# A change to a kernel

A Trainium2 kernel in raw Bass. Each change is traced through the code before it is run; then its result is given, and at the end why.

## The inputs

From the reference program:

~~~python
kernel_name = 'mk_recurrent_d2_jaxref_r8_f7e1cc'
~~~

The reference program's inputs, by name, type and shape:

~~~text
L0_attn_x: float32 [4, 256, 256]
L0_attn_Wq: float32 [256, 256]
L0_attn_Wk: float32 [256, 256]
L0_attn_Wv: float32 [256, 256]
L0_attn_Wo: float32 [256, 256]
L0_ffn_router_weight: float32 [16, 256]
L0_ffn_router_bias: float32 [16]
L0_ffn_gate_up_proj: float32 [16, 256, 512]
L0_ffn_gate_up_proj_bias: float32 [16, 512]
L0_ffn_down_proj: float32 [16, 256, 256]
L0_ffn_down_proj_bias: float32 [16, 256]
L1_attn_Wqk: float32 [256, 256]
L1_attn_bqk: float32 [256]
L1_attn_Wv: float32 [256, 256]
L1_attn_bv: float32 [256]
L1_attn_Wu: float32 [256, 256]
L1_attn_bu: float32 [256]
L1_attn_Wo: float32 [256, 256]
L1_attn_bo: float32 [256]
L1_attn_ln_g: float32 [256]
L1_attn_ln_b: float32 [256]
L1_ffn_router_w: float32 [256, 32]
L1_ffn_w_gate: float32 [32, 256, 96]
L1_ffn_w_up: float32 [32, 256, 96]
L1_ffn_w_down: float32 [32, 96, 256]
L1_ffn_ws_gate: float32 [256, 512]
L1_ffn_ws_up: float32 [256, 512]
L1_ffn_ws_down: float32 [512, 256]
~~~

## The kernel

This version passes the check below. Parts that the changes do not touch are left out, as marked.

~~~python
import concourse.bass as bass
from concourse import mybir
from contextlib import ExitStack
P = 128
D = 256
KD = D // P
TOK = 1024
NTT = TOK // P
TOPK = 4
HEADS, DH = 16, 16
BATCH, SEQ = 4, 256
HALF = 8
MASKED = 1.0e30
E0, F0 = 16, 256
E1, F1 = 32, 96
SH = 512
LIMIT, ALPHA = 7.0, 1.702
EPS = 1e-5
PARTS = 2.0 ** 15
HALF_ROWS = P // 2
# ... lines 21 to 23 left out
NT0, NT1 = tiles_needed(E0, P), tiles_needed(E1, HALF_ROWS)
C_ID, C_IOTA, C_TOK, C_MASK, C_TRI, C_BD, C_PMOD, C_PART, C_HALF, C_END = (0, 128, 256, 264, 520, 648, 776, 777, 778, 779)
# ... lines 26 to 39 left out
    for w, scale in ((0, -np.float32(DH) ** -0.5), (1, np.float32(1.0))):
# ... lines 41 to 46 left out
def build_program(nc, x, consts, wqkv0, wo0, wr0, rb0, gub0, dnb0, gu0, dn0,
# ... lines 48 to 51 left out
    with ctx:
# ... lines 53 to 57 left out
        ys_dram = [nc.dram_tensor(f"sorted_rows{n}", (nt * P, D), f32, kind="Internal").ap()
                   for n, nt in ((0, NT0), (1, NT1))]
        cst = sb("cst", [P, C_END])
        ident = cst[:, C_ID:C_ID + P]
# ... lines 62 to 73 left out
        big = sb("experts", [P, E0 * KD * 2 * F0 + E0 * KD * D])
# ... lines 75 to 77 left out
        gw = big[:, 0:4 * KD * 2 * F0].rearrange("p (s n) -> p s n", s=4)
        gu1_sb, dn1_sb = big[:, 0:GU1], big[0:F1, GU0:]
# ... lines 80 to 88 left out
        wo0_sb = sb("wo0", [P, KD, D])
# ... lines 90 to 92 left out
        bias_bf = sb("bias_bf", [P, 2 * F0 + D], bf16)
        gub_bf, dnb_bf = bias_bf[0:96, 0:2 * F0], bias_bf[:, 2 * F0:]
        xr = sb("xr", [P, NTT, D])
        xn = sb("xn", [P, NTT, D])
        att = sb("att", [P, 8192])
        til = sb("til", [P, 5120])
# ... lines 99 to 102 left out
        heads_qk = [big[:, at:at + 4096].rearrange("p (w q t) -> p w q t", w=2, q=4) for at in (4096, 8192)]
# ... lines 104 to 107 left out
        kvb = til[:, 0:512].rearrange("p (s g n) -> p s g n", s=2, g=2)
        xnT1 = att[:, 6144:8192].rearrange("p (k t) -> p k t", k=KD)
        rows1 = att[:, 0:6144].rearrange("p (w t n) -> p w t n", w=3, t=NTT)
        q1T = xn[:, :, :].rearrange("p t n -> p (t n)").rearrange("p (g t) -> p g t", g=2)
        xg = til[:, 0:1024].rearrange("p (s n) -> p s n", s=4)
        xgT = til[:, 1024:1536].rearrange("p (s k t) -> p s k t", s=2, k=KD)
        gbuf = til[:, 1536:2048].rearrange("p (s n) -> p s n", s=2)
        ubuf = til[:, 2048:2560].rearrange("p (s n) -> p s n", s=2)
# ... lines 116 to 123 stand in the diff
        shg = big[:, 6144:10240].rearrange("p (h m t) -> p h m t", h=2, m=4)
        shs = til[:, 2048:3072].rearrange("p (s t) -> p s t", s=2)
        a1T = til[:, 3072:3584].rearrange("p (s k t) -> p s k t", s=2, k=KD)
        fbuf = til[:, 3584:4096].rearrange("p (s n) -> p s n", s=2)
        fsig = til[:, 512:1536].rearrange("p (s n) -> p s n", s=4)
# ... lines 129 to 132 left out
        bmat = til[:, 2048:3072].bitcast(fp16).rearrange("p (i h n j) -> p i h n j", i=NTT, h=2, j=2)
        eqt = til[:, 3072:4096].bitcast(fp16).rearrange("p (i h n j) -> p i h n j", i=NTT, h=2, j=2)
# ... lines 135 to 137 left out
        ftanh, fsil, oTs = (rou[:, at:at + 512].rearrange("p (t n) -> p t n", t=2) for at in (2048, 2560, 3072))
# ... lines 139 to 144 left out
        wt_full, wt_rest = (rou[:, at:at + P].rearrange("p (t e) -> p t e", t=NTT) for at in (1024, 1152))
# ... lines 146 to 169 left out
        texi = sb("texi", [P, P], i32)
        selc = sb("selc", [96, NT0], bf16)
        bcol = sb("bcol", [P, 4, NT0])
# ... lines 173 to 175 left out
        wtile = sb("wtile", [P, NT1])
# ... lines 177 to 185 left out
        ps = ctx.enter_context(nc.psum_tensor("ps", [P, 8, 512], f32))
# ... lines 187 to 200 left out
        class Layer:
            def __init__(self, n):
# ... lines 203 to 208 left out
                self.xn_stored = sem(f"xn_stored{n}")
                self.xT_done = sem(f"xnT_done{n}")
# ... lines 211 to 216 left out
                self.wide_read = sem(f"wide_read{n}")
# ... lines 218 to 223 left out
                self.lists = sem(f"lists_owners_weights{n}")
                self.xg_full = [sem(f"gathered{n}_{j}") for j in range(4)]
                self.xgT_done = sem(f"gathered_turned{n}")
                self.xgT_ready = sem(f"xgT_ready{n}")
                self.gu_done = sem(f"gate_up_done{n}")
                if n == 0:
                    self.w_full = [sem(f"gate_up_weights_{j}") for j in range(4)]
                    self.bcol_done = sem("bias_columns_picked")
                    self.g_ready = sem("gate_ready")
                    self.u_ready = sem("up_ready")
                else:
                    self.gu_copied = sem("second_gate_up_copied")
                    self.dn_copied = sem("second_down_copied")
                    self.hT_done = sem("hidden_turned")
                    self.hT_ready = sem("hT_ready")
                self.sig_ready = sem(f"sigmoid_ready{n}")
                if n == 0:
                    self.h1_ready = sem("half_gated")
                self.h_ready = sem(f"hidden_ready{n}")
                self.y_done = sem(f"down_done{n}")
                self.y_ready = sem(f"weighted_ready{n}")
# ... lines 245 to 270 left out
            if v > 0:
                eng.wait_ge(s, v)
        def run_steps(total, body, stages):
            for u in range(min(lag for lag, _, _ in stages), total + max(lag for lag, _, _ in stages)):
                for lag, every, work in stages:
# ... lines 276 to 287 stand in the diff
            return (2, 3, 4, 4)[p] if s.n else (2, 3, 6, 7)[p]
        def pairs(s, i):
            return wbs[i][:, 0:12 * s.NT].rearrange("p (h n j) -> p h n j", h=2, j=2)
        def narrow_bank(s, i):
            return 5 + i % 2 if s.n else 4 + i % 2
        MIXED = (("up", 0), ("up", 1), ("keys", 0), ("up", 2), ("keys", 1), ("queries", 0), ("up", 3), ("keys", 2),
                 ("queries", 1), ("up", 4), ("keys", 3), ("queries", 2), ("up", 5), ("queries", 3))
# ... lines 295 to 303 left out
        def _(sp):
# ... lines 305 to 322 left out
            def store_xn(s):
                for i in range(NTT):
                    sp.wait_ge(s.xn_ready, i + 1)
                    sp.dma_start(xn_dram[s.n][i * P:(i + 1) * P, :], xn[:, i, :]).then_inc(s.xn_stored, 16)
            now = [sp.alloc_register(f"weights_of{j}") for j in range(4)]
# ... lines 328 to 330 left out
            def tile_weight(t):
                if t == 0:
                    sp.wait_ge(L[0].lists, 2)
# ... lines 334 to 336 left out
                if t >= 4:
                    sp.wait_ge(L[0].gu_done, t - 3)
                sp.dma_start(gw[:, t % 4, :], gu0[:, bass.ds(e, 1), :].rearrange("p o n -> p (o n)")).then_inc(L[0].w_full[t % 4], 16)
            def store_tiles(s):
                rows = ys_dram[s.n].rearrange("(t p) d -> t p d", p=P)
                def store(t, j):
                    sp.wait_ge(s.y_ready, t + 1)
                    sp.dma_start(rows[t], ybuf[:, j, :]).then_inc(s.y_stored[j], 16)
# ... lines 345 to 359 left out
            sp.wait_ge(L[0].gu_done, 1)
            sp.dma_start(wo0_sb[:, :, :], wo0).then_inc(s_small1, 16)
# ... lines 362 to 367 left out
            sp.wait_ge(L[0].y_done, NT0)
            def gate_up_columns(c):
                e = slice(c * 4, c * 4 + 4)
                sp.dma_start(gu1_sb.rearrange("p (e n) -> p e n", e=E1)[:, e, :], gu1[:, e, :]).then_inc(s_w1, 16)
            def down_rows(c):
                e = slice(c * 4, c * 4 + 4)
                sp.dma_start(dn1_sb.rearrange("p (e n) -> p e n", e=E1)[:, e, :], dn1[:, e, :]).then_inc(s_w1, 16)
# ... lines 375 to 397 left out
        def _(po):
# ... lines 399 to 429 left out
            def rotate(i):
                at = slice(i % 2 * P, (i % 2 + 1) * P)
# ... lines 432 to 440 left out
            def gate_row(i):
# ... lines 442 to 445 left out
                po.tensor_tensor(shift1[i // 4][:, i % 4, :], u1r[:, i, :], lnb_sb[:, :], ALU.mult).then_inc(s_rows, 1)
                po.wait_ge(s_rows, 2 * i + 1)
                po.tensor_tensor(u1r[:, i, :], u1r[:, i, :], lng_sb, ALU.mult).then_inc(s_rows, 1)
# ... lines 449 to 455 left out
            def gather_back(s):
                po.wait_ge(s.wexp_out, 2 + BATCH)
                for b in range(BATCH):
                    for r in range(2):
                        for half, rows in ((0, fsum), (1, fsum2)):
                            for i in (2 * b, 2 * b + 1):
                                k = 2 * r + half
                                ge(po, s_four[i % 2 * 2 + half], 32 * b + 16 * r)
                                po.indirect_dma_start(rows[:, i, :], None, ys_dram[s.n],
                                                      bass.IndirectOffsetOnAxis(ap=slotu[s.n][:, i * TOPK + k:i * TOPK + k + 1], axis=0),
                                                      compute_op=ALU.add if r or half else ALU.bypass).then_inc(s_four[i % 2 * 2 + half], 16)
            def tiles_stored(s):
                for j in range(4):
                    po.wait_ge(s.y_stored[j], 16 * ((s.NT - j + 3) // 4))
            link(po.memset(bias_f[:, :], 0.0))
            po.wait_ge(s_cst, 16)
            po.tensor_scalar(iota_m[:, :, :], iota.unsqueeze(2).broadcast_to([P, P, 2]), -63.5, None, ALU.add).then_inc(s_tab, 1)
            po.tensor_scalar(iota_t[:, :, :], iota[:, 0:P // 2].unsqueeze(2).broadcast_to([P, P // 2, 2]), float(P), None, ALU.mult).then_inc(s_tab, 1)
# ... lines 474 to 490 left out
        def _(ac):
            ac.wait_ge(s_dve, 1)
            ac.activation(rstd[:, 0:1], ones_e[:, 0:1], ACT.Sqrt)
            def turned(s, i):
                ac.wait_ge(s.xT_done, i + 1)
                ac.activation(s.xnT[:, :, i * P:(i + 1) * P],
                              ps[:, i % 2, 0:D].rearrange("p (k t) -> p k t", k=KD), ACT.Copy).then_inc(s.xnT_ready, 1)
            def narrow(s, i):
                ac.wait_ge(s.nar_done, i + 1)
                to = v_rows[:, i, :] if s.n == 0 else u1r[:, i, :]
                ac.activation(to, ps[:, narrow_bank(s, i), 0:D], ACT.Copy).then_inc(s.nar_read, 1)
            def wide(s, i):
                ac.wait_ge(s.wide_done, i + 1)
                if s.n == 0:
                    ac.activation(qkT[:, i // 4, i % 4 // 2, i % 2, :], ps[:, 4 + i % 4, :], ACT.Copy).then_inc(s.wide_read, 1)
                else:
                    ac.activation(rows1[:, 0:2, i, :], ps[:, 4 + i % 4, :].rearrange("p (w n) -> p w n", w=2), ACT.Copy)\
                      .then_inc(s.wide_read, 1)
# ... lines 509 to 511 left out
            def turn_and_project(s):
                if s.n == 0:
                    for i in range(NTT):
# ... lines 515 to 518 left out
                        ac.dma_start(xn_dram[0][i * P:(i + 1) * P, :], xn[:, i, :]).then_inc(s.xn_stored, 16)
# ... lines 520 to 532 left out
                for upto in columns:
                    for i in upto:
                        ac.wait_ge(s.eq_ready, i + 1)
                        ac.activation(bmat[:, i, :, 0:s.NT, :], eqt[:, i, :, 0:s.NT, :], ACT.Copy, scale=tokid[:, i:i + 1]).then_inc(s.b_ready, 1)
# ... lines 537 to 542 left out
                ac.activation(ahead[:, :], ones_e[:, 0:1], (ACT.Sigmoid, ACT.Silu)[s.n])
                for i in range(copied, NTT - 1):
                    wide(s, i)
            def value_columns(i):
                if i % 4 == 0:
                    ac.wait_ge(s_vst, (2, 8)[i // 4])
                ac.activation(vst[:, i, :, 0:DH], v_rows[:, i, :].rearrange("p (h d) -> p h d", d=DH), ACT.Copy).then_inc(s_vst, 1)
            def tiles(s):
                def turn(t, j):
                    ac.wait_ge(s.xgT_done, t + 1)
                    if t >= 2:
# ... lines 554 to 577 stand in the diff
                    if s.n == 0 and t == NT0 - 3:
                        ac.activation(ahead[:, :], ones_e[:, 0:1], ACT.Exp)
                def place_heads(t, j):
                    if 15 <= t < 26 or 27 <= t < 38:
                        half, k = t // 27, t - (15, 27)[t // 27]
                        if k == 0:
# ... lines 584 to 586 left out
                def bias_rows(t, j):
                    if t == 14:
                        ac.wait_ge(s.rank_done, 4 + NTT)
                        ac.activation(wt_turned, ps[:, 4, :].bitcast(bf16), ACT.Copy).then_inc(s.wexp_out, 1)
                    if t in (17, 19, 21, 23):
                        b = (t - 17) // 2
                        ac.wait_ge(s.rank_done, 5 + NTT + b)
                        ac.activation(fsum2[:, 2 * b:2 * b + 2, :], ps[:, 5 - b % 2, :].rearrange("p (t n) -> p t n", t=2), ACT.Copy)\
                          .then_inc(s.wexp_out, 1)
                def row_silu(i, j):
                    ac.wait_ge(s_z, i * 3 + 3)
                    vu = rows1[:, 1:3, i, :]
                    ac.activation(vu, vu, ACT.Silu).then_inc(s_e, 1)
                if s.n == 1:
                    ac.wait_ge(s.xn_stored, 16 * NTT)
                def last_wide(t, j):
                    if t == 0:
                        wide(s, NTT - 1)
# ... lines 605 to 611 stand in the diff
                def work(p, j):
                    h = 2 * p + half
                    ac.wait_ge(s_mx, h * 2 + 2)
                    for tt, cols in ((0, slice(0, P)), (1, slice(P, 3 * P))):
                        ins = ac.activation(pr[h % len(pr)][:, cols], pr[h % len(pr)][:, cols], ACT.Exp,
                                            bias=mxs[:, h % len(pr), tt:tt + 1], scale=-1.0)
                    ins.then_inc(s_exp, 1)
                return work
            def probs_turned_act(p, j):
# ... lines 621 to 623 left out
                ac.activation(prT[2 * p % 8 + 1], ps[:, 5, 0:3 * P], ACT.Copy).then_inc(s_pTa, 1)
            def attended(n, j):
# ... lines 626 to 628 left out
                ac.activation(otb[:, n % 2 * SEQ:(n % 2 + 1) * SEQ], ps[:, 6, n % 2 * SEQ:(n % 2 + 1) * SEQ], ACT.Copy).then_inc(s_otr, 1)
            def turned0(n, j):
                ac.wait_ge(s_oT, n + 1)
                ac.activation(oTs[:, n % 2, :], ps[:, 7, 0:SEQ], ACT.Copy).then_inc(s_oTr, 1)
            def gate_tanh(b, j):
                ac.wait_ge(s_sum, b + 1)
                ac.activation(ftanh, fsum[:, 2 * b:2 * b + 2, :], ACT.Tanh, scale=0.5).then_inc(s_fe, 1)
            def turned_rows(*tiles):
                return lambda n, j: [turned(L[1], i) for i in tiles]
# ... lines 638 to 646 left out
            def shared(n):
# ... lines 648 to 650 left out
                ac.activation(shs[:, n % 2, :], ps[:, n % 2, :], ACT.Silu).then_inc(s_shsig, 1)
# ... lines 652 to 671 left out
            for i in range(NTT):
# ... lines 673 to 680 left out
                ac.activation(fsig[:, i % 4, :], f1r[:, i, :], ACT.Silu).then_inc(L[1].fsig_ready, 1)
        @block.tensor
        def _(pe):
            now = [pe.alloc_register(f"expert_now{j}") for j in range(4)]
            before = [pe.alloc_register(f"expert_before{j}") for j in range(4)]
            def turn(s, i):
# ... lines 687 to 691 left out
                mm.then_inc(s.xT_done, 1)
# ... lines 693 to 711 left out
            def wide(s, i, parts=range(KD)):
# ... lines 713 to 718 left out
                else:
                    pe.wait_ge(s.wide_read, i - 3)
# ... lines 721 to 744 left out
            def place_weights(s, i):
                if i == 0:
                    pe.wait_ge(s.wide_read, NTT)
# ... lines 748 to 752 left out
            def tile_experts(s):
                pe.wait_ge(s.ab_ready, NTT + 1)
                pe.matmul(ps[:, 3, 384:384 + P], texcol[:, :].broadcast_to([P, P]), ident, start=True, stop=True).then_inc(s.rank_done, 1)
# ... lines 756 to 823 left out
            def tiles(s):
                pe.wait_ge(s.lists, 2)
                if s.n == 1:
                    pe.wait_ge(s_w1, 256)
                    pe.wait_ge(s_tab1, 80)
                gu, dn = gu1_sb, (dn0_sb, dn1_sb)[s.n]
                def experts(g, j):
                    if g > 0:
# ... lines 832 to 837 stand in the diff
                        pe.wait_ge(s.xgT_ready, t - 1)
                    for k in range(KD):
                        mm = pe.transpose(ps[:, j % 2, k * P:(k + 1) * P], xg[:, j, k * P:(k + 1) * P], ident)
# ... lines 841 to 896 stand in the diff
                        pe.wait_ge(s.ab_ready, 2 * NTT + 2)
                        for i in range(NTT):
                            mm = pe.transpose(ps[:, 4, :].bitcast(bf16)[:, i * P:(i + 1) * P], wt_parts[:, i, :, :, :].rearrange("p g u e -> p (g u e)"), ident_bf)
                        mm.then_inc(s.rank_done, 1)
                    if t in (17, 19, 21, 23):
                        b = (t - 17) // 2
                        if b == 0:
                            pe.wait_ge(s_bias, 176)
                        pe.wait_ge(s.wexp_out, 2 + max(b - 1, 0))
                        for tt in range(2):
                            i = 2 * b + tt
# ... lines 908 to 914 stand in the diff
                        wide(s, NTT - 1)
                    if t == 1 and s.n == 0:
                        pe.wait_ge(s.wide_read, 6)
                        pe.wait_ge(s_bsp, 1)
                        for m in range(4):
                            mm = pe.matmul(ps[:, 5, m * NT0:(m + 1) * NT0], gub_bf[:, m * P:(m + 1) * P], selc[:, :], start=True, stop=True)
                        mm.then_inc(s.bcol_done, 1)
                if s.n == 0:
                    def first_heads(t, j):
                        if t == NT0 - 1:
# ... lines 925 to 931 stand in the diff
                    pe.wait_ge(L[0].xgT_ready, NT0)
                    pe.wait_ge(L[0].u_ready, NT0)
                if n == 8:
                    pe.wait_ge(s_heads[1], 16 * 32)
                if n >= 1:
                    pe.wait_ge(s_mx, 8 * n)
                at = n // 4 % 2 * SEQ
                for tt, cols in ((0, slice(0, P)), (1, slice(P, 3 * P))):
                    for r in range(4):
                        rows = slice(32 * r, 32 * r + DH)
                        mm = pe.matmul(ps[:, r, cols], heads_qk[n // 8][rows, 0, n % 4, at + tt * P:at + (tt + 1) * P],
                                       heads_qk[n // 8][rows, 1, n % 4, at:at + (tt + 1) * P], start=True, stop=True)
# ... lines 944 to 961 left out
            def attend(n, j):
                if n == 0:
                    pe.wait_ge(L[0].y_ready, NT0)
# ... lines 965 to 993 left out
            def project0(tt):
                def work(b, j):
# ... lines 996 to 1003 left out
            def rows_ahead(turns, routers):
                def work(n, j):
# ... lines 1006 to 1036 left out
            def keys_values(b):
                if b == 0:
                    pe.wait_ge(L[1].y_ready, NT1)
# ... lines 1040 to 1091 left out
        def _(ve):
            chain = [0]
            second = [[ve.alloc_register(f"second_expert{n}_{j}") for j in range(4)] for n in range(2)]
# ... lines 1095 to 1113 left out
            def picks(s, p):
                E = s.E
# ... lines 1116 to 1132 left out
            def marks(s, p):
                E, two = s.E, slice(2 * p, 2 * p + 2)
# ... lines 1135 to 1139 left out
                with nc.allow_low_precision("zeros and ones: a token's four experts differ"):
                    link(ve.tensor_tensor(halves, ohp[:, :, 0:2, :], ohp[:, :, 2:4, :], ALU.add))
                    ve.tensor_tensor(mcnt[:, 0:NTT * E].rearrange("p (t e) -> p t e", e=E)[:, two, :],
                                     halves[:, :, 0, :], halves[:, :, 1, :], ALU.add).then_inc(s.m_ready, 1)
# ... lines 1144 to 1146 left out
            def route(s):
                E, NT = s.E, s.NT
# ... lines 1149 to 1171 left out
                for i in range(NTT):
                    ve.tensor_tensor(eqt[:, i, :, 0:NT, :], iota_t[:, 0:NT, :].unsqueeze(1).broadcast_to([P, 2, NT, 2]),
                                     tile16[:, i, :, :].unsqueeze(2).broadcast_to([P, 2, NT, 2]), ALU.is_equal).then_inc(s.eq_ready, 1)
# ... lines 1175 to 1178 left out
                ve.tensor_scalar(texcol[:, :], texcol[:, :], float(E - 1), None, ALU.min).then_inc(s.ab_ready, 1)
                ve.tensor_scalar(slotu[s.n][:, :], slotf[:, :], 63.5, None, ALU.add).then_inc(s_dve, 1)
# ... lines 1181 to 1183 left out
                ve.scalar_tensor_tensor(out=gidx[:, 0:NT], in0=ps[:, 2, 0:NT], scalar=-1.0, in1=wtile[:, 0:NT], op0=ALU.add, op1=ALU.add)\
                  .then_inc(s.lists, 1)
# ... lines 1186 to 1189 left out
                ins.then_inc(s.lists, 1)
# ... lines 1191 to 1205 left out
            def weight_parts():
                w = wtop[:, :, :].rearrange("p t (h j) -> p t h j", j=2)
                rest = tile0[:, :].rearrange("p (t h j) -> p t h j", h=2, j=2)
                with nc.allow_low_precision("the weights in three parts of fp16, exact to fp32"):
                    link(ve.tensor_scalar(wq[:, :, :, 0, :], w, PARTS, None, ALU.mult))
                    link(ve.scalar_tensor_tensor(out=rest, in0=w, scalar=PARTS, in1=wq[:, :, :, 0, :], op0=ALU.mult, op1=ALU.subtract))
                    link(ve.tensor_copy(wq[:, :, :, 1, :], rest))
                    link(ve.tensor_tensor(wq[:, :, :, 2, :], rest, wq[:, :, :, 1, :], ALU.subtract))
            def bias_weights(t, j):
                chosen = ohs[0][:, 0:NTT * TOPK * E0].rearrange("p (t k e) -> p t k e", t=NTT, e=E0)
                if t == 10:
                    link(ve.tensor_tensor(wt_prod, chosen, wtop[:, :, :].unsqueeze(3).broadcast_to([P, NTT, TOPK, E0]), ALU.mult))
                    ve.tensor_copy(ident_bf, ident)
                if t == 11:
                    link(ve.tensor_reduce(wt_full, wt_prod.rearrange("p t k e -> p t e k"), AX.X, ALU.add))
                if t == 12:
                    with nc.allow_low_precision("the weights in three parts of bf16, exact to fp32"):
                        link(ve.tensor_copy(wt_parts[:, :, 0:3, 0, :], wt_full.unsqueeze(2).broadcast_to([P, NTT, 3, E0])))
                        link(ve.tensor_tensor(wt_rest, wt_full, wt_parts[:, :, 0, 0, :], ALU.subtract))
                if t == 13:
                    with nc.allow_low_precision("the weights in three parts of bf16, exact to fp32"):
# ... lines 1227 to 1229 left out
            def weights(s):
                NT = s.NT
                def weight_columns(i):
                    for h in range(2):
                        ins = ve.tensor_tensor(pairs(s, i)[:, h, :, :].rearrange("p (a t) j -> p a t j", a=3),
                                               eqt[:, i, h, 0:NT, :].unsqueeze(1).broadcast_to([P, 3, NT, 2]),
# ... lines 1236 to 1244 stand in the diff
                return work
            def tiles(s):
                F = s.F
                def bias_columns(t, j):
                    if t == 0:
                        ve.wait_ge(s.bcol_done, 1)
                        picked = ps[:, 5, 0:4 * NT0].rearrange("p (m t) -> p m t", m=4)
                        ve.tensor_copy(bcol[:, 0:2, :], picked[:, 0:2, :])
# ... lines 1253 to 1300 stand in the diff
                            ve.wait_ge(s_small1, 48)
                            ve.wait_ge(s.wide_read, NTT)
                            ve.wait_ge(s.nar_read, NTT)
                        row = rows1[:, w, i, :]
                        ve.tensor_tensor(row, row, b768_sb[:, w * D:(w + 1) * D], ALU.add).then_inc(s_z, 1)
                    return work
# ... lines 1307 to 1314 stand in the diff
            rows_normal(L[0], 0, 4, 1)
            variances(L[0], 1)
            rows_normal(L[0], 4, NTT, 2)
            ve.wait_ge(s_cst, 16)
            ve.tensor_copy(tri_bf[:, :], cst[:, C_TRI:C_TRI + P]).then_inc(s_cbf, 1)
            route(L[0])
            tiles(L[0])
            def smallest(p, j):
                for h in (2 * p, 2 * p + 1):
# ... lines 1324 to 1326 left out
                    for tt, cols in ((0, slice(0, P)), (1, slice(P, 3 * P))):
                        ve.tensor_tensor_reduce(out=pr[h % len(pr)][:, cols], in0=ps[:, h % 4, cols], in1=maskz[:, (1 - tt) * P:2 * P],
                                                scale=1.0, scalar=3.0e38, op0=ALU.add, op1=ALU.min,
# ... lines 1330 to 1335 left out
            def scale_rows(n, j):
# ... lines 1337 to 1340 left out
                ve.tensor_tensor(ost.rearrange("p t (h d) -> p t h d", d=DH), o[:, :, :, 0:DH],
                                 rec[:, :, :].unsqueeze(3).broadcast_to([P, 2, HALF, DH]), ALU.mult).then_inc(s_on, 1)
            def row_sums(b, j):
                for c in range(4):
                    ve.wait_ge(s_four[c], 32 * (b + 1))
                rows = slice(2 * b, 2 * b + 2)
                ve.tensor_tensor(fsum[:, rows, :], fsum[:, rows, :], fsum2[:, rows, :], ALU.add).then_inc(s_sum, 1)
            def gate0(b, j):
                ve.wait_ge(s_fe, b + 1)
                ve.scalar_tensor_tensor(out=fsil, in0=ftanh, scalar=1.0, in1=fsum[:, 2 * b:2 * b + 2, :], op0=ALU.add, op1=ALU.mult).then_inc(s_sil, 1)
            def residual(b, j):
                ve.wait_ge(s_sil, b + 1)
                ve.wait_ge(s_wo, b + 1)
                ve.scalar_tensor_tensor(out=fsil, in0=fsil, scalar=0.5, in1=ps[:, 7, :].rearrange("p (t n) -> p t n", t=2),
                                        op0=ALU.mult, op1=ALU.mult).then_inc(s_s, 1)
            def add_residual(b, j):
                ve.wait_ge(s_s, b + 1)
                rows = xr[:, bass.ds(b * 2, 2), :]
                ve.tensor_tensor(rows, rows, fsil, ALU.add).then_inc(s_x1, 1)
            def row_stats(b, j):
                ve.wait_ge(s_x1, b + 1)
                for tt in range(2):
                    ve.bn_stats(bnst[:, bass.ds(b * 2 + tt, 1), :].rearrange("p o n -> p (o n)"),
                                xr[:, bass.ds(b * 2 + tt, 1), :].rearrange("p o n -> p (o n)")).then_inc(s_x1n, 1)
            def row_moments(n):
# ... lines 1366 to 1370 left out
                ve.tensor_scalar(sd[:, t0:t1], mv[:, t0:t1, 1], EPS, None, ALU.add).then_inc(L[1].ve_ready, 1)
# ... lines 1372 to 1391 left out
            def elu(b):
# ... lines 1393 to 1395 left out
                ve.scalar_tensor_tensor(out=q1r[:, two, :], in0=q1r[:, two, :], scalar=0.0, in1=qexp[:, two, :],
                                        op0=ALU.max, op1=ALU.add).then_inc(s_row1, 1)
            def shared(n):
                ve.wait_ge(s_shsig, n + 1)
                ve.tensor_tensor(shg[:, n // 4, n % 4, :], shs[:, n % 2, :], ps[:, 2 + n % 2, :], ALU.mult).then_inc(s_shr, 1)
            def combine(i):
# ... lines 1402 to 1404 left out
                ve.tensor_tensor(f1r[:, i, :], four[:, 0, :], four[:, 1, :], ALU.add).then_inc(s_f1, 1)
            elu(0)
            elu(1)
            for what, n in MIXED:
# ... lines 1409 to 1414 left out
                elif what == "keys":
# ... lines 1416 to 1418 left out
                    ve.tensor_tensor(kvb[:, n % 2, :, :], ps[:, 6 + n % 2, 0:D].rearrange("p (g n) -> p g n", g=2),
                                     bdiag.unsqueeze(1).broadcast_to([P, 2, P]), ALU.mult).then_inc(s_kvr, 1)
# ... lines 1421 to 1442 left out
                done["scale", i] = mark(ve.tensor_tensor(a1r[:, i, :], a1r[:, i, :], u1r[:, i, :], ALU.mult))
# ... lines 1444 to 1475 left out
def kernel(**inputs):
# ... lines 1477 to 1480 left out
    def rows(w):
        return np.ascontiguousarray(w.reshape(-1, P, w.shape[-1]).transpose(1, 0, 2))
    def experts(w):
# ... lines 1484 to 1517 left out
~~~

## The check

Each version is built for the chip and then run in the instruction-level simulator with its race detector on. The run must end, and the outputs must be finite and agree with the reference within bounds. A version can fail by a data race, a semaphore race, a deadlock, NaN or inf, wrong values, a read of memory that it has not written, or a refusal by the build. The simulator fills memory that was never written with NaN and refuses most reads of bytes that still belong to an earlier tile.

## Change 1, to the kernel above

~~~diff
--- before.py
+++ after.py
@@ -116,8 +116,13 @@
         sig = til[:, 2560:3072].rearrange("p (s n) -> p s n", s=2)
         hT = til[:, 3584:4096].rearrange("p (s k t) -> p s k t", s=2, k=KD)
         ybuf = til[:, 4096:5120].rearrange("p (s n) -> p s n", s=4)
-        gu_second = [bias_bf[:, :].bitcast(f32), til[:, 1536:1920]]
-        dn_second = [wo0_sb[0:F1, n, :] for n in range(2)]
+        xgT1 = til[:, 1024:2048].rearrange("p (s c k t) -> p s c k t", s=2, c=2, k=KD)
+        rows_h = til[:, 2048:2560].rearrange("p (s c n) -> p s c n", s=2, c=2)
+        sig1 = til[:, 2560:3072].rearrange("p (s c n) -> p s c n", s=2, c=2)
+        hT1 = til[0:F1, 3584:4096].rearrange("p (s c t) -> p s c t", s=2, c=2)
+        xn_free = xn[:, :, :].rearrange("p t n -> p (t n)")
+        gu_second = [xn_free[:, n * 384:(n + 1) * 384] for n in range(4)]
+        dn_second = [wo0_sb[0:F1, n, :] for n in range(2)] + [xn_free[0:F1, 1536 + n * D:1536 + (n + 1) * D] for n in range(2)]
         pr = [til[:, 384 * n:384 * (n + 1)] for n in range(6)]
         prT = [til[:, 384 * n:384 * (n + 1)] for n in range(6, 9)] + [big[:, 14336 + 384 * n:14336 + 384 * (n + 1)] for n in range(5)]
         otb = til[:, 3584:4096]
@@ -276,12 +281,12 @@
                     v = u - lag
                     if v % every == 0 and 0 <= v < total:
                         work(v // every, v // every % (body // every))
-        def run_tiles(s, stages, rows=()):
-            body = 8 if s.n else 4
+        def run_tiles(s, stages):
             def slot4(work):
                 return lambda t, j: work(t, t % 4)
-            tile_stages = [(lag, every, slot4(work)) for lag, every, work in stages]
-            run_steps(s.NT, body, tile_stages + (list(rows) if s.n else []))
+            run_steps(s.NT, 4, [(lag, every, slot4(work)) for lag, every, work in stages])
+        def run_double_tiles(stages):
+            run_steps(NT1 // 2, NT1 // 2, stages)
         def run_pairs(stages):
             run_steps(BATCH * HEADS // 2, BATCH * HEADS // 2, stages)
         def logits_bank(s, p):
@@ -554,24 +559,33 @@
                         ac.wait_ge(s.gu_done, t - 1)
                     ac.activation(xgT[:, j % 2, :, :], ps[:, j % 2, 0:D].rearrange("p (k t) -> p k t", k=KD), ACT.Copy)\
                       .then_inc(s.xgT_ready, 1)
+                def turn_two(p, j):
+                    ac.wait_ge(s.xgT_done, 2 * p + 2)
+                    if p >= 2:
+                        ac.wait_ge(s.gu_done, 2 * p - 2)
+                    ac.activation(xgT1[:, p % 2, :, :, :], ps[:, p % 2, :].rearrange("p (c k t) -> p c k t", c=2, k=KD), ACT.Copy)\
+                      .then_inc(s.xgT_ready, 1)
                 def gate(t, j):
-                    if s.n == 0:
-                        ac.wait_ge(s.g_ready, t + 1)
-                        ac.activation(sig[:, j % 2, 0:s.F], gbuf[:, j % 2, :], ACT.Sigmoid, scale=ALPHA)\
-                          .then_inc(s.sig_ready, 1)
-                    else:
-                        ac.wait_ge(s.gu_done, t + 1)
-                        if t >= 2:
-                            ac.wait_ge(s.h_ready, t - 1)
-                        ac.activation(sig[:, j % 2, 0:s.F], ps[:, 2 + j % 2, 0:s.F], ACT.Silu)\
-                          .then_inc(s.sig_ready, 1)
+                    ac.wait_ge(s.g_ready, t + 1)
+                    ac.activation(sig[:, j % 2, 0:s.F], gbuf[:, j % 2, :], ACT.Sigmoid, scale=ALPHA)\
+                      .then_inc(s.sig_ready, 1)
+                def gate_two(p, j):
+                    ac.wait_ge(s.gu_done, 2 * p + 2)
+                    if p >= 2:
+                        ac.wait_ge(s.h_ready, p - 1)
+                    ac.activation(sig1[:, p % 2, :, 0:F1], ps[:, 2 + p % 2, 0:4 * F1].rearrange("p (c n) -> p c n", c=2)[:, :, 0:F1], ACT.Silu)\
+                      .then_inc(s.sig_ready, 1)
+                def weigh_two(p, j):
+                    for t in (2 * p, 2 * p + 1):
+                        weigh(t, t % 4)
                 def weigh(t, j):
                     ac.wait_ge(s.y_done, t + 1)
                     if t >= 4:
                         ac.wait_ge(s.y_stored[j], (t - j) * 4)
                     if t == 0:
                         ac.wait_ge(s.lists, 3)
-                    ac.activation(ybuf[:, j, :], ps[:, 6 + j % 2, 0:D], ACT.Copy, scale=wtile[:, t:t + 1])\
+                    y = ps[:, 6 + t % 2, 0:D] if s.n == 0 else ps[:, 6 + t // 2 % 2, t % 2 * D:(t % 2 + 1) * D]
+                    ac.activation(ybuf[:, j, :], y, ACT.Copy, scale=wtile[:, t:t + 1])\
                       .then_inc(s.y_ready, 1)
                     if s.n == 0 and (34 <= t < 38 or t >= NT0 - 4):
                         value_columns(t - 34 if t < 38 else t - (NT0 - 8))
@@ -605,7 +619,7 @@
                 if s.n == 0:
                     run_tiles(s, [(0, 1, turn), (0, 1, last_wide), (4, 1, weigh), (1, 1, gate), (1, 1, place_heads), (2, 1, bias_rows)])
                 else:
-                    run_tiles(s, [(0, 1, turn), (0, 1, last_wide), (4, 1, weigh), (1, 1, gate)], [(3, 6, row_silu)])
+                    run_double_tiles([(0, 1, turn_two), (0, 1, last_wide), (1, 1, gate_two), (2, 1, weigh_two), (3, 3, row_silu)])
             turn_and_project(L[0])
             tiles(L[0])
             def probs(half):
@@ -832,6 +846,60 @@
                         for a, b in zip(before, now):
                             pe.reg_mov(a, b)
                     pe.load(now, texi[0:1, g * 4:g * 4 + 4])
+                def experts_of_four(g, j):
+                    pe.load((now, before)[g % 2], texi[0:1, g * 4:g * 4 + 4])
+                def expert(t):
+                    return pe.snap((now, before)[t // 4 % 2][t % 4], min_val=0, max_val=s.E - 1)
+                def turn_two(p, j):
+                    if p >= 2:
+                        pe.wait_ge(s.xgT_ready, p - 1)
+                    for c in range(2):
+                        t = 2 * p + c
+                        pe.wait_ge(s.xg_full[t % 4], (t // 4 + 1) * 16)
+                        for k in range(KD):
+                            mm = pe.transpose(ps[:, p % 2, c * D + k * P:c * D + (k + 1) * P], xg[:, t % 4, k * P:(k + 1) * P], ident)
+                        mm.then_inc(s.xgT_done, 1)
+                def up_two(p, j):
+                    if p >= 2:
+                        pe.wait_ge(s.h_ready, p - 1)
+                    pe.wait_ge(s.xgT_ready, p + 1)
+                    w = 2 * F1
+                    for c in range(2):
+                        t = 2 * p + c
+                        at = slice(c * w, (c + 1) * w)
+                        pe.wait_ge(s.gu_copied, t + 1)
+                        e = expert(t)
+                        for k in range(KD):
+                            pe.matmul(ps[0:HALF_ROWS, 2 + p % 2, at], xgT1[:, p % 2, c, k, 0:HALF_ROWS], gu[:, bass.ds(e * (KD * w) + k * w, w)],
+                                      start=(k == 0), stop=(k == KD - 1))
+                            mm = pe.matmul(ps[HALF_ROWS:P, 2 + p % 2, at], xgT1[:, p % 2, c, k, HALF_ROWS:P], gu_second[t % 4][:, k * w:(k + 1) * w],
+                                           start=(k == 0), stop=(k == KD - 1))
+                        mm.then_inc(s.gu_done, 1)
+                def turn_h_two(p, j):
+                    if p == 0:
+                        pe.wait_ge(s.wide_read, NTT)
+                    pe.wait_ge(s.h_ready, p + 1)
+                    if p >= 2:
+                        pe.wait_ge(s.hT_ready, p - 1)
+                    for c in range(2):
+                        mm = pe.transpose(ps[0:F1, 4 + p % 2, c * P:(c + 1) * P], rows_h[:, p % 2, c, 0:F1], ident)
+                    mm.then_inc(s.hT_done, 1)
+                def down_two(p, j):
+                    if p >= 2:
+                        pe.wait_ge(s.y_ready, 2 * p - 2)
+                    if p == 1:
+                        pe.wait_ge(s.lists, 3)
+                    pe.wait_ge(s.hT_ready, p + 1)
+                    for c in range(2):
+                        t = 2 * p + c
+                        at = slice(c * D, (c + 1) * D)
+                        pe.wait_ge(s.dn_copied, t + 1)
+                        e = expert(t)
+                        pe.matmul(ps[0:HALF_ROWS, 6 + p % 2, at], hT1[:, p % 2, c, 0:HALF_ROWS], dn[0:F1, bass.ds(e * D, D)],
+                                  start=True, stop=True)
+                        mm = pe.matmul(ps[HALF_ROWS:P, 6 + p % 2, at], hT1[:, p % 2, c, HALF_ROWS:P], dn_second[t % 4],
+                                       start=True, stop=True)
+                        mm.then_inc(s.y_done, 1)
                 def turn(t, j):
                     pe.wait_ge(s.xg_full[j], (t + (4 - j)) * 4)
                     if t >= 2:
@@ -841,56 +909,30 @@
                     mm.then_inc(s.xgT_done, 1)
                 def up(t, j):
                     if t >= 2:
-                        pe.wait_ge(s.u_ready if s.n == 0 else s.h_ready, t - 1)
+                        pe.wait_ge(s.u_ready, t - 1)
                     b0, w = 2 + j % 2, 2 * s.F
                     pe.wait_ge(s.xgT_ready, t + 1)
-                    if s.n == 0:
-                        pe.wait_ge(s.w_full[j], (t + (4 - j)) * 4)
-                        for m in range(4):
-                            for k in range(KD):
-                                mm = pe.matmul(ps[:, b0, m * P:(m + 1) * P], gw[:, j, k * w + m * P:k * w + (m + 1) * P],
-                                               xgT[:, j % 2, k, :], start=(k == 0), stop=(k == KD - 1))
-                    else:
-                        pe.wait_ge(s.gu_copied, t + 1)
-                        e = pe.snap(now[j], min_val=0, max_val=s.E - 1)
+                    pe.wait_ge(s.w_full[j], (t + (4 - j)) * 4)
+                    for m in range(4):
                         for k in range(KD):
-                            pe.matmul(ps[0:HALF_ROWS, b0, 0:w], xgT[:, j % 2, k, 0:HALF_ROWS], gu[:, bass.ds(e * (KD * w) + k * w, w)],
-                                      start=(k == 0), stop=(k == KD - 1))
-                            mm = pe.matmul(ps[HALF_ROWS:P, b0, 0:w], xgT[:, j % 2, k, HALF_ROWS:P], gu_second[j % 2][:, k * w:(k + 1) * w],
-                                           start=(k == 0), stop=(k == KD - 1))
+                            mm = pe.matmul(ps[:, b0, m * P:(m + 1) * P], gw[:, j, k * w + m * P:k * w + (m + 1) * P],
+                                           xgT[:, j % 2, k, :], start=(k == 0), stop=(k == KD - 1))
                     mm.then_inc(s.gu_done, 1)
-                def turn_h(t, j):
+                def down(t, j):
                     if t == 0:
-                        pe.wait_ge(s.wide_read, NTT)
-                    pe.wait_ge(s.h_ready, t + 1)
-                    if t >= 2:
-                        pe.wait_ge(s.hT_ready, t - 1)
-                    for k in range(s.KF):
-                        mm = pe.transpose(ps[0:s.FP, 4 + j % 2, k * P:(k + 1) * P], ubuf[:, j % 2, k * s.FP:(k + 1) * s.FP], ident)
-                    mm.then_inc(s.hT_done, 1)
-                def down(t, j):
-                    if t == 0 and s.n == 0:
                         pe.wait_ge(s.wide_read, NTT)
                     if t >= 2:
                         pe.wait_ge(s.y_ready, t - 1)
                     if t == 1:
                         pe.wait_ge(s.lists, 3)
-                    if t == 0 and s.n == 0:
+                    if t == 0:
                         pe.wait_ge(s_dn0, 80)
-                    pe.wait_ge(s.h_ready if s.n == 0 else s.hT_ready, t + 1)
-                    if s.n == 1:
-                        pe.wait_ge(s.dn_copied, t + 1)
+                    pe.wait_ge(s.h_ready, t + 1)
                     e = pe.snap((now if j == 0 else before)[j], min_val=0, max_val=s.E - 1)
-                    if s.n == 0:
-                        for k in range(s.KF):
-                            mm = pe.matmul(ps[:, 6 + j % 2, 0:D], hT[0:s.FP, j % 2, k, :],
-                                           dn[0:s.FP, bass.ds(e * (s.KF * D) + k * D, D)],
-                                           start=(k == 0), stop=(k == s.KF - 1))
-                    else:
-                        pe.matmul(ps[0:HALF_ROWS, 6 + j % 2, 0:D], hT[0:F1, j % 2, 0, 0:HALF_ROWS], dn[0:F1, bass.ds(e * D, D)],
-                                  start=True, stop=True)
-                        mm = pe.matmul(ps[HALF_ROWS:P, 6 + j % 2, 0:D], hT[0:F1, j % 2, 0, HALF_ROWS:P], dn_second[j % 2],
-                                       start=True, stop=True)
+                    for k in range(s.KF):
+                        mm = pe.matmul(ps[:, 6 + j % 2, 0:D], hT[0:s.FP, j % 2, k, :],
+                                       dn[0:s.FP, bass.ds(e * (s.KF * D) + k * D, D)],
+                                       start=(k == 0), stop=(k == s.KF - 1))
                     mm.then_inc(s.y_done, 1)
                 def bias_rows(t, j):
                     if t == 14:
@@ -908,7 +950,7 @@
                             mm = pe.matmul(ps[:, 5 - b % 2, tt * D:(tt + 1) * D], wt_turned[:, i * P:(i + 1) * P], dnb_bf, start=True, stop=True)
                         mm.then_inc(s.rank_done, 1)
                 def weights(t, j):
-                    for i in (((0, 1, 2), (3, 4), (5, 6, 7), ()), ((0, 1, 2, 3), (4, 5), (6, 7), ()))[s.n][t] if t < 4 else ():
+                    for i in (((0, 1, 2), (3, 4), (5, 6, 7), ()), ((0, 1, 2, 3), (4, 5, 6, 7), (), ()))[s.n][t] if t < 4 else ():
                         place_weights(s, i)
                 def begin(t, j):
                     if t == 0:
@@ -925,7 +967,8 @@
                             scores(0, 0)
                     run_tiles(s, [(1, 1, up), (0, 1, turn), (0, 4, experts), (0, 1, begin), (1, 1, weights), (1, 1, bias_rows), (3, 1, first_heads), (3, 1, down)])
                 else:
-                    run_tiles(s, [(0, 1, turn), (0, 1, begin), (1, 1, up), (1, 1, weights), (0, 4, experts), (2, 1, turn_h), (3, 1, down)])
+                    run_double_tiles([(0, 1, turn_two), (0, 1, begin), (2, 1, turn_h_two), (0, 2, experts_of_four), (1, 1, up_two), (1, 1, weights),
+                                      (2, 1, down_two)])
             def scores(n, j):
                 if n == 0:
                     pe.wait_ge(s_heads[0], 16 * 32)
@@ -1236,9 +1279,9 @@
                                                wq[:, i, h, :, :].unsqueeze(2).broadcast_to([P, 3, NT, 2]), ALU.mult)
                     ins.then_inc(s.ab_ready, 1)
                 def work(t, j):
-                    for i in ((range(6), (6, 7), ()), (range(4), (4, 5), (6, 7)))[s.n][t] if t < 3 else ():
+                    for i in ((range(6), (6, 7), ()), (range(4), (4, 5, 6, 7), ()))[s.n][t] if t < 3 else ():
                         weight_columns(i)
-                    if t == 3:
+                    if t == (3, 2)[s.n]:
                         ve.wait_ge(s.rank_done, 3 + NTT)
                         link(ve.tensor_reduce(wtile[:, 0:NT], ps[:, 7, D:D + 3 * NT].rearrange("p (a t) -> p t a", a=3), AX.X, ALU.add))
                         ve.tensor_scalar(wtile[:, 0:NT], wtile[:, 0:NT], 1.0 / PARTS, None, ALU.mult).then_inc(s.lists, 1)
@@ -1253,48 +1296,51 @@
                         link(ve.tensor_scalar(bcol[:, 2:4, :], picked[:, 2:4, :], 1.0, None, ALU.add))
                 def gate(t, j):
                     ve.wait_ge(s.gu_done, t + 1)
-                    if s.n == 0:
-                        gu = ps[:, 2 + j % 2, :].rearrange("p (m t) -> p m t", m=4)
-                        g2, u2 = (a[:, j % 2, :].rearrange("p (m t) -> p m t", m=2) for a in (gbuf, ubuf))
-                        ve.tensor_scalar(g2[:, 0, :], gu[:, 0, :], bcol[:, 0, t:t + 1], LIMIT, ALU.add, ALU.min)
-                        ve.tensor_scalar(g2[:, 1, :], gu[:, 1, :], bcol[:, 1, t:t + 1], LIMIT, ALU.add, ALU.min).then_inc(s.g_ready, 1)
-                        ve.tensor_scalar(u2[:, 0, :], gu[:, 2, :], bcol[:, 2, t:t + 1], LIMIT + 1.0, ALU.add, ALU.min)
-                        ve.tensor_scalar(u2[:, 1, :], gu[:, 3, :], bcol[:, 3, t:t + 1], LIMIT + 1.0, ALU.add, ALU.min).then_inc(s.u_ready, 1)
-                        ve.wait_ge(s.u_ready, t + 1)
-                        ve.scalar_tensor_tensor(out=ubuf[:, j % 2, :], in0=ubuf[:, j % 2, :], scalar=1.0 - LIMIT, in1=gbuf[:, j % 2, :],
-                                                op0=ALU.max, op1=ALU.mult).then_inc(s.h1_ready, 1)
-                        ve.wait_ge(s.h1_ready, t + 1)
-                        ve.wait_ge(s.sig_ready, t + 1)
-                        if t >= 2:
-                            ve.wait_ge(s.y_done, t - 1)
-                        ve.tensor_tensor(hT[:, j % 2, :, :], ubuf[:, j % 2, :].rearrange("p (m t) -> p m t", m=2),
-                                         sig[:, j % 2, :].rearrange("p (m t) -> p m t", m=2), ALU.mult).then_inc(s.h_ready, 1)
-                    else:
-                        ve.wait_ge(s.sig_ready, t + 1)
-                        if t >= 2:
-                            ve.wait_ge(s.hT_done, t - 1)
-                        ve.tensor_tensor(ubuf[:, j % 2, 0:F], sig[:, j % 2, 0:F], ps[:, 2 + j % 2, F:2 * F], ALU.mult).then_inc(s.h_ready, 1)
-                def copy_gate_up(t, j):
-                    if t == 0:
+                    gu = ps[:, 2 + j % 2, :].rearrange("p (m t) -> p m t", m=4)
+                    g2, u2 = (a[:, j % 2, :].rearrange("p (m t) -> p m t", m=2) for a in (gbuf, ubuf))
+                    ve.tensor_scalar(g2[:, 0, :], gu[:, 0, :], bcol[:, 0, t:t + 1], LIMIT, ALU.add, ALU.min)
+                    ve.tensor_scalar(g2[:, 1, :], gu[:, 1, :], bcol[:, 1, t:t + 1], LIMIT, ALU.add, ALU.min).then_inc(s.g_ready, 1)
+                    ve.tensor_scalar(u2[:, 0, :], gu[:, 2, :], bcol[:, 2, t:t + 1], LIMIT + 1.0, ALU.add, ALU.min)
+                    ve.tensor_scalar(u2[:, 1, :], gu[:, 3, :], bcol[:, 3, t:t + 1], LIMIT + 1.0, ALU.add, ALU.min).then_inc(s.u_ready, 1)
+                    ve.wait_ge(s.u_ready, t + 1)
+                    ve.scalar_tensor_tensor(out=ubuf[:, j % 2, :], in0=ubuf[:, j % 2, :], scalar=1.0 - LIMIT, in1=gbuf[:, j % 2, :],
+                                            op0=ALU.max, op1=ALU.mult).then_inc(s.h1_ready, 1)
+                    ve.wait_ge(s.h1_ready, t + 1)
+                    ve.wait_ge(s.sig_ready, t + 1)
+                    if t >= 2:
+                        ve.wait_ge(s.y_done, t - 1)
+                    ve.tensor_tensor(hT[:, j % 2, :, :], ubuf[:, j % 2, :].rearrange("p (m t) -> p m t", m=2),
+                                     sig[:, j % 2, :].rearrange("p (m t) -> p m t", m=2), ALU.mult).then_inc(s.h_ready, 1)
+                def gate_two(p, j):
+                    ve.wait_ge(s.sig_ready, p + 1)
+                    if p >= 2:
+                        ve.wait_ge(s.hT_done, p - 1)
+                    ve.tensor_tensor(rows_h[:, p % 2, :, 0:F], sig1[:, p % 2, :, 0:F],
+                                     ps[:, 2 + p % 2, 0:4 * F].rearrange("p (c n) -> p c n", c=2)[:, :, F:2 * F], ALU.mult).then_inc(s.h_ready, 1)
+                def copy_gate_up(p, j):
+                    if p == 0:
                         ve.wait_ge(s_w1, 256)
                         ve.wait_ge(s.lists, 2)
-                    if t >= 2:
-                        ve.wait_ge(s.gu_done, t - 1)
-                    if j == 0:
-                        ve.load(second[t // 4 % 2], texi[0:1, HALF_ROWS + t:HALF_ROWS + t + 4])
-                    e = ve.snap(second[t // 4 % 2][j], min_val=0, max_val=s.E - 1)
-                    ve.tensor_copy(gu_second[t % 2], gu1_sb[:, bass.ds(e * (KD * 2 * F), KD * 2 * F)]).then_inc(s.gu_copied, 1)
-                def copy_down(t, j):
-                    if t >= 2:
-                        ve.wait_ge(s.y_done, t - 1)
-                    e = ve.snap(second[t // 4 % 2][j], min_val=0, max_val=s.E - 1)
-                    ve.tensor_copy(dn_second[t % 2], dn1_sb[:, bass.ds(e * D, D)]).then_inc(s.dn_copied, 1)
-                def turned(t, j):
-                    ve.wait_ge(s.hT_done, t + 1)
-                    if t >= 2:
-                        ve.wait_ge(s.y_done, t - 1)
-                    ve.tensor_copy(hT[0:s.FP, j % 2, 0:s.KF, :],
-                                   ps[0:s.FP, 4 + j % 2, 0:s.KF * P].rearrange("p (k t) -> p k t", t=P)).then_inc(s.hT_ready, 1)
+                        ve.wait_ge(s.xT_done, NTT)
+                        ve.wait_ge(s.xn_stored, 16 * NTT)
+                    if p % 2 == 0:
+                        ve.load(second[p // 2 % 2], texi[0:1, HALF_ROWS + 2 * p:HALF_ROWS + 2 * p + 4])
+                    for t in (2 * p, 2 * p + 1):
+                        if t >= 4:
+                            ve.wait_ge(s.gu_done, t - 3)
+                        e = ve.snap(second[t // 4 % 2][t % 4], min_val=0, max_val=s.E - 1)
+                        ve.tensor_copy(gu_second[t % 4], gu1_sb[:, bass.ds(e * (KD * 2 * F), KD * 2 * F)]).then_inc(s.gu_copied, 1)
+                def copy_down(p, j):
+                    for t in (2 * p, 2 * p + 1):
+                        if t >= 4:
+                            ve.wait_ge(s.y_done, t - 3)
+                        e = ve.snap(second[t // 4 % 2][t % 4], min_val=0, max_val=s.E - 1)
+                        ve.tensor_copy(dn_second[t % 4], dn1_sb[:, bass.ds(e * D, D)]).then_inc(s.dn_copied, 1)
+                def turned_two(p, j):
+                    ve.wait_ge(s.hT_done, p + 1)
+                    if p >= 2:
+                        ve.wait_ge(s.y_done, 2 * p - 2)
+                    ve.tensor_copy(hT1[:, p % 2, :, :], ps[0:F, 4 + p % 2, 0:2 * P].rearrange("p (c t) -> p c t", c=2)).then_inc(s.hT_ready, 1)
                 def row_bias(w):
                     def work(i, j):
                         if i == 0 and w == 0:
@@ -1307,8 +1353,8 @@
                 if s.n == 0:
                     run_tiles(s, [(1, 1, bias_columns), (1, 1, gate), (0, 1, weights(s)), (0, 1, bias_weights)])
                 else:
-                    run_tiles(s, [(-1, 1, copy_gate_up), (2, 1, turned), (1, 1, gate), (1, 1, copy_down), (0, 1, weights(s))],
-                              [(0, 6, row_bias(0)), (1, 6, row_bias(1)), (2, 6, row_bias(2))])
+                    run_double_tiles([(0, 1, copy_gate_up), (0, 1, weights(s)), (2, 1, turned_two), (1, 1, gate_two), (1, 1, copy_down),
+                                      (0, 3, row_bias(0)), (1, 3, row_bias(1)), (2, 3, row_bias(2))])
             link(ve.memset(ones_e[:, :], 1.0))
             ve.memset(ones_bf[:, :], 1.0).then_inc(s_cbf, 1)
             variances(L[0], 0)
~~~

### Trace

1. The hunks, in the diff's order.
 - Views: `xgT1` (til 1024:2048), `rows_h` (2048:2560), `sig1` (2560:3072), `hT1` (3584:4096, 96 partitions). `gu_second` gets four slots in xn 0:1536. `dn_second` gets two in wo0 and two in xn 1536:2048.
 - Runner: `run_tiles` loses its rows argument; `run_double_tiles` runs NT1 // 2 pairs.
 - Scalar: `turn_two`, `gate_two`, `weigh_two`. `weigh` reads bank 6 + t//2%2, columns t%2*256, in layer 1.
 - Tensor: `experts_of_four`, `expert`, `turn_two` (banks 0/1), `up_two` (2/3), `turn_h_two` (4/5), `down_two` (6/7). Layer 1 branches leave `up` and `down`; `place_weights` runs in two steps.
 - Vector: weight columns in two steps with wtile at step 2; `gate_two`, four-slot copies and `turned_two`; row stages every 3.

2. Trip counts. The old rows ran every 6 tiles for 8 rows, which fits NT1 = 48, so there are 24 pairs, and every 3 gives 8 rows again. `row_silu` for i = 7 lies at u = 24, inside range(0, 27). It waits `s_z` 24, given by row_bias(2) at u = 23 on Vector. The counts agree.

3. Registers on Tensor. At u = 0, g = 0 fills `now`; at u = 2, g = 1 fills `before`; at u = 4, g = 2 refills `now`. At u = 4, `up_two(3)` uses tiles 6, 7 and `down_two(2)` uses tiles 4, 5, all in `before`. At u = 3, `down_two(1)` has already taken tiles 2, 3 from `now`. At the end g = 11 reads texi 44:48. Vector's `second` at u = 4 refills set 0 while `copy_down(3)` takes set 1; its last load is texi 108:112, within 128. The two sets suffice.

4. Does xn still hold needed data when `gu_second` is written? `copy_gate_up(0)` has `ve.wait_ge(s.xT_done, NTT)` and `ve.wait_ge(s.xn_stored, 16 * NTT)`. The turns and the stores have read xn by then. `q1T` shares these bytes, but its Tensor inputs come after the tiles in Tensor's order. These lines order the handover.

5. Slot reuse, middle trip p = 5 (tiles 10, 11).
 - `gu_second` slot 2 last held tile 6; `gu_done` 7 is waited, which is tile 6 done.
 - `dn_second` slot 2: `y_done` 7, likewise.
 - `xgT1` slot 1 held pair 3; `gu_done` 8 covers tiles 0 to 7.
 - `sig1` slot 1: `h_ready` 4, pair 3. `rows_h`: `hT_done` 4. `hT1`: `y_done` 8.
 Every count frees exactly the pair or tile it replaces.

6. Does `hT1` overwrite `eqt` (til 3072:4096, 128 words per i) too early? Slot 0 covers i = 4, 5 and slot 1 covers i = 6, 7. `weights(s)` finishes all eight at u = 1, while `turned_two(0)` at u = 2 also waits `hT_done` 1. Tensor reaches that only after `h_ready` 1, given by `gate_two(0)` at u = 1, whose stage follows `weights(s)`. The range is free by then.

7. Deadlock at u = 2. Vector waits `rank_done` 3 + NTT before `turned_two(0)`. Tensor at u = 2 runs `turn_two(2)` (`xgT_ready` 1), `turn_h_two(0)` (`h_ready` 1, from Vector u = 1), `up_two(1)` (`gu_copied` 4, from Vector u = 1), then places 4 to 7. None of these needs Vector's u = 2. `down_two(0)` then waits `hT_ready` 1, which Vector gives next. `copy_gate_up(p)` needs `gu_done` 2p - 2, from Tensor's u = p - 1. No cycle shows. The lines placing the weights and Pool's gather waits are left out; `xgT_done` still counts tiles.

8. PSUM, banks 0 to 5. Banks 0/1 take four transposes per pair, and Scalar waits `xgT_done` 2p + 2, so the whole bank is finished before it is read. `turn_two` waits `xgT_ready` p - 1 before reuse. Banks 2/3: `gate_two` waits `gu_done` 2p + 2; Vector reads after `sig_ready` p + 1; `up_two` waits `h_ready` p - 1. The two row halves lie in different quadrants, and the c = 0 groups end before c = 1 clears bits, so accumulation holds under the PSUM page's zero-region rule. Banks 4/5: one `hT_done` after both transposes, and reuse after `hT_ready` p - 1. Each read starts after the last write of its pair.

9. PSUM, banks 6 and 7. Bank 7 also held the weight sums in columns 256:400. `down_two(1)` waits `lists` 3, after Vector's read. For reuse, `y_ready` 2p - 2 covers pair p - 2.
 What of the read against the same pair's second half? In `down_two`, each c ends with `mm.then_inc(s.y_done, 1)`. Take p = 2: c = 0 writes bank 6 columns 0:256 and raises `y_done` to 5. Tensor then waits only `dn_copied` 6, given by Vector, and writes c = 1 into bank 6 columns 256:512 on all four quadrants.
 Scalar's `weigh_two(2)` calls `weigh(4, 0)`, whose wait is `ac.wait_ge(s.y_done, t + 1)`, that is 5. It then reads `ps[:, 6 + t // 2 % 2, t % 2 * D:(t % 2 + 1) * D]`, bank 6 columns 0:256.

10. Does anything hold tile 5's matmuls away from that read? Tensor's c = 1 does not wait on `y_ready` for tile 4, and Scalar does not wait for `y_done` 6. The `y_stored` wait concerns ybuf only. For t = 0 the extra `lists` 3 wait orders Scalar after Vector's reduction, which Tensor does not wait for before its c = 1 write, so even there no edge exists. Every pair to p = 23 (tiles 46, 47) repeats it.

11. Are disjoint columns enough? The Trainium skill's PSUM page states that a Tensor write and a Scalar read in one bank and one 32-partition quadrant at once raise a collision, even at different columns, and advises guarding by bank × quadrant. Both accesses here cover partitions 0 to 127 of the same bank. In the old layer 1 code adjacent tiles alternated banks 6 and 7, so the t + 1 wait sufficed there. The kernel's own `lists` 3 wait before the down step into bank 7 separates disjoint columns of one bank in the same way.

12. Remaining places. Scalar reads of SBUF or PSUM and Vector's four-dimensional views are within their tensors: `sig1` uses 0:96 of 128, and `rows_h` likewise. `y_ready` and `y_done` keep tile counts, so `store_tiles` and `keys_values` still match. `dn_second[2:4]` is written after the xn waits, by Vector's order. No other fault appears.

13. Weighing. Slots, registers, aliases and progress hold up. The one fault is that `weigh` for the even tile of a pair starts after the first `y_done`, while Tensor's matmul for the odd tile writes the same PSUM bank with no order between them. The unordered pair exists on every trip, and with immediate waits the overlap is likely in time. A PSUM bank conflict reported as a data race is the forecast.

Verdict before the run: it fails with a data race (chance of passing: 8 in 100).

### Result

The version failed with a data race.

~~~text
PsumBankConflict: PSUM bank conflict (core 0): Activation READ(ps) and the earlier PE WRITE(ps) both use PSUM bank 6, partitions 0-31, and nothing orders them: the earlier instruction is PE instruction #1430 and engine Activation is only synchronized with PE instructions through #1429.
Prior Instruction I-5863 :  PE Matmult out=[dt.float32@ps_set+3328:[[4096, 64], [1, 256]]] in=[dt.float32@experts_set:R[PE_tmp_5861][[24576, 96], [1, 256]], dt.float32@til_set+3712:[[5120, 96], [1, 64]]] start_tensor_calc=True stop_tensor_calc=True tile_size=(128, 64) tile_position=(0, 0) 
Current Instruction I-2438 : ACT Activation wait:S[lists_owners_weights1]>=3 out=[dt.float32@til_set+4096:[[5120, 128], [1, 256]]] in=[dt.float32@ps_set+3072:[[4096, 128], [1, 256]], 0, dt.float32@wtile_set:[[48, 128], [1, 1]], 0] func=ActivationFunctionType.Copy  update:S[weighted_ready1]++1
~~~

## Trying a fix

Steps 9 to 11 found this. PE's write at ps+3328 is tile 1, bank 6 from column 256; Activation's read at ps+3072 is tile 0. `ac.wait_ge(s.y_done, t + 1)` counts PE #1429 but not #1430. Layer 1's even tile must count both.

~~~diff
--- before.py
+++ after.py
@@ -580,5 +580,5 @@
                         weigh(t, t % 4)
                 def weigh(t, j):
-                    ac.wait_ge(s.y_done, t + 1)
+                    ac.wait_ge(s.y_done, t + 1 if s.n == 0 else t // 2 * 2 + 2)
                     if t >= 4:
                         ac.wait_ge(s.y_stored[j], (t - j) * 4)
~~~

In layer 1 both reads of pair p now wait for `y_done` 2p + 2, after its last matmul, and `down_two` reuses the bank only after `y_ready` covers the pair. The second tile's matmuls need only `dn_copied` from Vector's earlier step, so the later wait closes no cycle. Layer 0 keeps its count. What remains is a fault hidden behind the first, such as an alias of the xn slots or weight columns in a left-out line. Chance of passing: 82 in 100.

The patched version passed the check.

The pass confirms that no second fault lay behind the first in the simulator; the patched version was not run on a chip. The patch cures the fault: both reads of a pair now follow the pair's last down matmul, and layer 0 keeps its count. It gives up weighing an even tile while the odd tile's down matmuls still run. The pairs, the shared banks and the four-slot copies all stay. The printed code shows no other place to mend.

## Why change 1 failed

The rule that decides the case comes from the PSUM page of the Trainium skill: guard by bank × quadrant, not by address. Before the change, layer 1 tiles alternated banks through `6 + j % 2`, so a wait for the tile's own matmuls was sufficient. A chip would be harmed when the accesses overlap: that page measures a collision error, with wrong data for the reader, even at disjoint columns.

The trace in hindsight. Steps 9 to 11 decided it, and they hold in their conclusion. Step 10 had already put the first pair in the set, which is the pair that the message names. One reason in step 10 is false: Tensor does wait for Vector's reduction before tile 1's write, since `down_two(0)` waits `hT_ready` 1, which `turned_two(0)` gives after the reduction in Vector's order. The conclusion stands, because that edge does not put Tensor's write before Scalar's read. The message's `wtile` row of 48 confirms the NT1 = 48 inferred in step 2. Step 4's order for `q1T` and step 7's freedom from deadlock rested partly on left-out lines; the patched version, which keeps those parts, passed, and that settles them for the simulator.

To carry over. When two tiles are packed into one PSUM bank, check that a Scalar or Vector read of one half is ordered against the Tensor writes of the other half that share a quadrant with it, whichever of the two goes first, since disjoint columns of one bank and quadrant still collide.
